# A change to a kernel

A Trainium2 kernel in raw Bass. Each change is traced through the code before it is run; then its result is given, and at the end why.

## The inputs

From the reference program:

~~~python
kernel_name = 'mk_gnn_preln_d4_gnn_r32_f25be0'
~~~

The reference program's inputs, by name, type and shape:

~~~text
x: float32 [50000, 64]
src: int32 [50000]
dst: int32 [50000]
edge_attr_64: float32 [50000, 64]
L0_gnn_W_self0: float32 [64, 64]
L0_gnn_W_neigh0: float32 [64, 64]
L0_gnn_b0: float32 [64]
L0_gnn_W_self1: float32 [64, 64]
L0_gnn_W_neigh1: float32 [64, 64]
L0_gnn_b1: float32 [64]
L1_gnn_l1_wq: float32 [64, 128]
L1_gnn_l1_bq: float32 [128]
L1_gnn_l1_wk: float32 [64, 128]
L1_gnn_l1_bk: float32 [128]
L1_gnn_l1_wv: float32 [64, 128]
L1_gnn_l1_bv: float32 [128]
L1_gnn_l1_ws: float32 [64, 64]
L1_gnn_l1_bs: float32 [64]
L1_gnn_l2_wq: float32 [64, 128]
L1_gnn_l2_bq: float32 [128]
L1_gnn_l2_wk: float32 [64, 128]
L1_gnn_l2_bk: float32 [128]
L1_gnn_l2_wv: float32 [64, 128]
L1_gnn_l2_bv: float32 [128]
L1_gnn_l2_ws: float32 [64, 64]
L1_gnn_l2_bs: float32 [64]
L2_gnn_W1: float32 [128, 64]
L2_gnn_b1: float32 [128]
L2_gnn_W2: float32 [128, 128]
L2_gnn_b2: float32 [128]
L2_gnn_W3: float32 [64, 128]
L2_gnn_b3: float32 [64]
L3_gnn_W_m1: float32 [192, 64]
L3_gnn_b_m1: float32 [64]
L3_gnn_W_m2: float32 [64, 64]
L3_gnn_b_m2: float32 [64]
L3_gnn_W_u1: float32 [64, 64]
L3_gnn_b_u1: float32 [64]
L3_gnn_W_u2: float32 [64, 64]
L3_gnn_b_u2: float32 [64]
L3_gnn_ln_gamma: float32 [64]
L3_gnn_ln_beta: float32 [64]
~~~

## The kernel

This version passes the check below. Parts that the changes do not touch are left out, as marked.

~~~python
import concourse.bass as bass
from concourse import mybir
from contextlib import ExitStack
N = 50000
E = 50000
D = 64
DH = 128
NT = 100
W = 128
T = N // NT
G = 5
GROUPS = T // G
HI, LO = 20, 25
HB = 8
CH = 125
EPAD = 391 * W + W
# ... lines 17 to 23 stand in the diff
ALU = mybir.AluOpType
ACT = mybir.ActivationFunctionType
AX = mybir.AxisListType.X
LN = "red cen sq var ln rstd nrm "
CONV = ("oh he tr_h ht tr_o oht mm_g gt exp_g prod dot tr_a fwd seg sub exp tr_p wm agg den rec state_in state tr ct mm ")
PASS_STAGES = {
    0: LN,
    1: "oh agg deg max rec ev state tr ct mm out",
    2: "oh agg ev state tr ct mm xadd " + LN,
    3: CONV + "out",
    4: CONV + "xadd rsc " + LN,
# ... lines 35 to 42 stand in the diff
         7: "idx hs x", 8: "idx hs ea x"}
STORES = {0: "a", 1: "a", 2: "a b", 3: "a", 4: "a b", 5: "a", 6: "a", 7: "a b c", 8: "b"}
EDGE_PASSES = range(1, 9)
def rank(table, p, name):
    return sum(name in table[q].split() for q in range(p))
def start(p, name):
    return 2 + (GROUPS + 2 * (name == "oh")) * rank(PASS_STAGES, p, name)
# ... lines 50 to 63 left out
def build(nc, a, out):
    ctx = ExitStack()
    with ctx:
# ... lines 67 to 126 left out
        u1b = sb("u1b", [64, 1])
# ... lines 128 to 132 left out
        oh = sb("oh", [128, 2, G, NT])
# ... lines 134 to 154 left out
        z1, z2 = (sb(f"z{k}", [128, 2, G * D]) for k in (1, 2))
        sg = sb("sg", [128, 2, G, 65])
        uz, ue = (sb(f"u{k}", [64, 2, G * NT]) for k in "ze")
# ... lines 158 to 161 left out
        xrow = sb("xrow", [2 * G, W], I32)
        xrf = sb("xrf", [2 * G, W])
# ... lines 164 to 189 left out
        P = ctx.enter_context(nc.psum_tensor("psum_all", [128, 8 * 512], F32))
        def pb(k, cols=512, off=0):
            return P[:, k * 512 + off:k * 512 + off + cols]
# ... lines 193 to 196 left out
        S = {n: sem(f"st_{n}") for n in NAMES}
# ... lines 198 to 206 left out
        s_ea = sem("edge_features_padded")
# ... lines 208 to 224 left out
        baton = {p: sem(f"baton{p}") for p in EDGE_PASSES}
        SELF = {1: Ht[0], 2: Ht[1], 3: Ht[2], 4: Ht[3], 5: Ht[4], 6: Ht[5], 7: Ht[6], 8: Ht[7]}
        TABLE = dict(SELF)
        TABLE[8] = Ht[8]
        XIN = {0: a["x"], 2: a["x"], 4: X1, 7: X2, 8: X3}
# ... lines 230 to 244 stand in the diff
            with eng.If(xmaxc > W):
                if prepare is not None:
                    prepare()
                    hold(eng)
# ... lines 249 to 254 left out
        def at(eng, xb, k):
            return eng.snap(xb, min_val=1, max_val=1 << 30) + k
        block = ctx.enter_context(nc.Block())
        @block.sync
        def _(sp):
# ... lines 260 to 290 left out
            sp.dma_start(u1b[:, :], a["L3_gnn_b_u1"].rearrange("(n o) -> n o", o=1)).then_inc(s_load, 16)
# ... lines 292 to 312 left out
            sp.dma_start(eapad[0:E, :].rearrange("(p t) f -> p (t f)", p=80),
                         a["edge_attr_64"].rearrange("(p t) f -> p (t f)", p=80)).then_inc(s_ea, 16)
# ... lines 315 to 326 left out
            for p in range(NPASS):
# ... lines 328 to 331 left out
                if p == 8:
                    sp.wait_ge(s_ea, 16)
                names = LOADS[p].split()
                with sp.Fori(0, GROUPS // 2) as i:
# ... lines 336 to 342 left out
                    for par in range(2):
# ... lines 344 to 358 left out
                        if "ea" in names:
                            sp.wait_ge(S["tr_e"], before(p, "tr_e", g, par))
# ... lines 361 to 364 left out
                        if "x" in names:
                            reader = "cen" if p == 0 else "xadd"
                            sp.wait_ge(S[reader], before(p, reader, g, par))
                            sp.dma_start(xres[:, par, :, :], tiles_of(XIN[p])[:, tile0, :]).then_inc(L["x"][par], 16)
                    if p:
                        for par in range(2):
                            def body(j):
                                sp.wait_ge(baton[p], at(sp, xb, 0))
                                hold(sp)
                                loads = 0
                                for u in range(G):
# ... lines 376 to 381 left out
                                    if p in (3, 4):
                                        for h in range(2):
                                            sp.dma_start(xrow[h * G + u:h * G + u + 1, :],
# ... lines 385 to 388 left out
                                        sp.dma_start(xea[:, u, :], eapad[bass.ds(s1, W), :]).then_inc(x_in, 16)
                                        loads += 1
                                sp.reg_add(xin, xin, 16 * loads)
                                sp.wait_ge(x_in, sp.snap(xin, min_val=1, max_val=1 << 30))
# ... lines 393 to 400 stand in the diff
            def const(ins):
                nonlocal k
                k += 1
# ... lines 404 to 413 left out
            const(nc.gpsimd.affine_select(out=ident[:, :], in_=ident[:, :], compare_op=ALU.not_equal, fill=1.0, base=0,
# ... lines 415 to 427 left out
            const(nc.gpsimd.memset(xflag[:, :, :], -BIG))
            const(nc.gpsimd.memset(flagw[:, :, :, :], -BIG))
# ... lines 430 to 448 left out
            for p in range(1, NPASS):
# ... lines 450 to 454 left out
                with pool.Fori(0, GROUPS // 2) as i:
# ... lines 456 to 465 left out
                    for par in range(2):
                        def body(j):
                            pool.wait_ge(baton[p], at(pool, xb, 1))
# ... lines 469 to 478 left out
        def _(pe):
# ... lines 480 to 564 left out
            for p in range(1, NPASS):
                pass_written(pe, p - 1)
                pe.reg_mov(xb, 1)
                with pe.Fori(0, GROUPS // 2) as i:
                    g = i * 2
                    xmaxc = pe.value_load(maxc[0:1, bass.ds(i, 1)], min_val=0, max_val=E)
                    def need(name, par):
                        pe.wait_ge(S[name], done(p, name, g, par))
                    def freed(name, par):
                        pe.wait_ge(S[name], before(p, name, g, par))
# ... lines 575 to 601 left out
                    if p in (1, 2):
# ... lines 603 to 609 left out
                        for par in range(2):
                            need("ct", par)
                            freed("out" if p == 1 else "xadd", par)
                            bias = brow[f"s{p - 1}"][0:1, :, :].rearrange("p u f -> p (u f)")
# ... lines 614 to 619 left out
                    elif p == 5:
# ... lines 621 to 627 left out
                        for par in range(2):
                            need("ct", par)
                            freed("out", par)
                            bias = brow["g1"][0:1, :, :].rearrange("p u f -> p (u f)")
# ... lines 632 to 638 left out
                    elif p == 6:
                        for par in range(2):
# ... lines 641 to 644 left out
                            ins.then_inc(S["tr"], 1)
# ... lines 646 to 649 left out
                        for par in range(2):
# ... lines 651 to 654 left out
                            ins.then_inc(S["mm2"], 1)
                    elif p == 7:
                        for par in range(2):
# ... lines 658 to 662 left out
                            ins.then_inc(S["tr"], 1)
# ... lines 664 to 671 left out
                    elif p in (3, 4):
                        l = p - 3
                        end = "out" if p == 3 else "xadd"
                        for par in range(2):
# ... lines 676 to 680 left out
                            ins.then_inc(S["tr_h"], 1)
                        for par in range(2):
# ... lines 683 to 685 left out
                            turn_onehots(4 * par, oh[:, par, :, :]).then_inc(S["tr_o"], 1)
# ... lines 687 to 705 left out
                        for par in range(2):
                            need("wm", par)
                            q = 4 * par
                            weighted_sums(q, par, oh[:, par, :, :]).then_inc(S["agg"], 1)
                            def prepare():
                                pe.wait_ge(baton[p], at(pe, xb, 1))
                                hold(pe)
                                turn_rows(q, par, flags[:, par, 1, :]).then_inc(baton[p], 1)
                                pe.wait_ge(baton[p], at(pe, xb, 4))
                                hold(pe)
                                pick(q, oh[:, par, :, :]).then_inc(baton[p], 1)
                            def body(j):
                                pe.wait_ge(baton[p], at(pe, xb, 8))
                                hold(pe)
                                turn_onehots(q, xoh).then_inc(baton[p], 1)
                                pe.wait_ge(baton[p], at(pe, xb, 10))
                                hold(pe)
                                node_to_edge(q, par).then_inc(baton[p], 1)
                                pe.wait_ge(baton[p], at(pe, xb, 13))
                                hold(pe)
                                turn(pb(q, W)[0:2 * G, :], al[:, par, :], ident[:, :]).then_inc(baton[p], 1)
                                pe.wait_ge(baton[p], at(pe, xb, 18))
# ... lines 728 to 730 left out
                                pe.wait_ge(baton[p], at(pe, xb, 20))
# ... lines 732 to 735 left out
                                pe.wait_ge(baton[p], at(pe, xb, 24))
# ... lines 737 to 739 left out
                        for par in range(2):
                            need("state", par)
                            for u in range(G):
                                ins = turn(pb(4 * par, NT, u * NT), c128[:, par, u, :], ident[0:NT, 0:NT])
                            ins.then_inc(S["tr"], 1)
                        for par in range(2):
                            need("ct", par)
# ... lines 747 to 752 left out
                    else:
                        for par in range(2):
                            pe.wait_ge(L["hs"][par], loaded(p, "hs", g))
                            freed("pre", par)
                            for u in range(G):
                                ins = turn(pb(4 * par, NT, u * NT)[0:65, :], hs66[:, par, u, 0:65], ident[0:NT, 0:NT])
# ... lines 759 to 765 stand in the diff
                            for u in range(G):
                                ins = mm(pb(4 * par + 1, D, u * D)[0:NT, :], hT[0:65, par, u * NT:(u + 1) * NT],
                                         m1w[:, 1, :], start=True, stop=True)
                            ins.then_inc(S["mm_y"], 1)
                        for par in range(2):
                            pe.wait_ge(L["ea"][par], 5 * loaded(p, "ea", g))
                            need("oht", par)
                            hold(pe)
                            turn_features(4 * par, ea[:, par, :, :]).then_inc(S["tr_e"], 1)
                        for par in range(2):
                            pe.wait_ge(gathered[par], gathered_at(p, g))
                            need("yt", par)
                            need("et", par)
                            messages(4 * par, par, m65[:, par, :, :]).then_inc(S["mm_z"], 1)
                        for par in range(2):
                            q = 4 * par
                            need("silu", par)
                            message_sums(q, par, oh[:, par, :, :]).then_inc(S["agg"], 1)
                            def body(j):
                                pe.wait_ge(baton[p], at(pe, xb, 5))
                                hold(pe)
                                turn_onehots(q, xoh).then_inc(baton[p], 1)
                                pe.wait_ge(baton[p], at(pe, xb, 7))
                                hold(pe)
                                turn_features(q, xea).then_inc(baton[p], 1)
# ... lines 791 to 797 stand in the diff
                        for par in range(2):
                            need("state", par)
                            for u in range(G):
                                ins = turn(pb(4 * par + 2, NT, u * NT)[0:65, :], c65[:, par, u, :], ident[0:NT, 0:NT])
                            ins.then_inc(S["tr"], 1)
                        for par in range(2):
                            need("ct", par)
                            mm(pb(4 * par + 3, G * NT)[0:D, :], mu[:, :], ctb[0:65, par, :], start=True, stop=True)\
                                .then_inc(S["mm"], 1)
                        for par in range(2):
                            need("usilu", par)
# ... lines 809 to 811 left out
                            ins.then_inc(S["mm2"], 1)
        @block.scalar
        def _(act):
            fn = nc.scalar.activation
# ... lines 816 to 821 left out
            for n in ACT_STAGES.split():
# ... lines 823 to 826 left out
            for p in range(NPASS):
# ... lines 828 to 830 left out
                if p == 2:
                    fn(dinv[:, :], deg[:, :], ACT.Ln, bias=epsc[0:NT, 1:2]).then_inc(s_act, 1)
                    act.wait_ge(s_act, 1)
                    fn(dinv[:, :], dinv[:, :], ACT.Exp, scale=-0.5).then_inc(s_act, 1)
                with act.Fori(0, GROUPS // 2) as i:
# ... lines 836 to 838 left out
                    def need(name, par):
                        act.wait_ge(S[name], done(p, name, g, par))
                    def freed(name, par):
                        act.wait_ge(S[name], before(p, name, g, par))
# ... lines 843 to 845 left out
                    if p in (1, 2, 5, 6):
                        bank, rows = {1: (1, 128), 2: (1, 128), 5: (1, D), 6: (2, 128)}[p]
                        for par in range(2):
                            need("tr", par)
                            freed("mm", par)
                            fn(ctb[0:rows, par, :], pb(4 * par + bank, G * NT)[0:rows, :], ACT.Copy).then_inc(S["ct"], 1)
                    if p == 1:
                        for par in range(2):
                            need("mm", par)
                            act.wait_ge(ST["a"][par], stored_before(p, "a", g))
                            fn(w3[:, par, :, :], tiles(pb(4 * par + 2, G * D)[0:NT, :], D), ACT.Relu).then_inc(S["out"], 1)
# ... lines 857 to 860 left out
                    if p == 6:
                        for par in range(2):
                            need("mm", par)
                            freed("mm2", par)
                            fn(h6T[:, par, :], pb(4 * par + 3, G * NT), ACT.Relu, bias=g2b[:, 0:1]).then_inc(S["relu"], 1)
                        for par in range(2):
                            store("a", par, w3[:, par, :, :], "out", OUTA[p])
                    if p == 7:
                        for par in range(2):
                            need("sub", par)
                            fn(w1[:, par, :, :], w1[:, par, :, :], ACT.Exp).then_inc(S["exp"], 1)
                    if p in (3, 4):
                        for par in range(2):
                            need("tr_h", par)
                            fn(hT[:, par, :], pb(4 * par, G * NT)[0:66, :], ACT.Copy).then_inc(S["ht"], 1)
                        for par in range(2):
                            need("tr_o", par)
                            fn(ohT[:, par, :], P[0:NT, (4 * par + 2) * 512:(4 * par + 2) * 512 + G * W], ACT.Copy)\
                                .then_inc(S["oht"], 1)
                        for par in range(2):
                            need("mm_g", par)
                            fn(gS[:, par, :, :], two_banks(4 * par, NT, G * 65), ACT.Copy).then_inc(S["gt"], 1)
                        for par in range(2):
                            need("sub", par)
                            fn(rowm[:, par, 3, :], rowm[:, par, 2, :], ACT.Exp).then_inc(S["exp"], 1)
                        for par in range(2):
                            def body(j):
                                act.wait_ge(baton[p], at(act, xb, 9))
                                fn(ohT[:, par, :], P[0:NT, (4 * par + 2) * 512:(4 * par + 2) * 512 + G * W], ACT.Copy)\
                                    .then_inc(baton[p], 1)
                                act.wait_ge(baton[p], at(act, xb, 17))
                                fn(rowm[:, par, 3, :], rowm[:, par, 2, :], ACT.Exp).then_inc(baton[p], 1)
                                act.wait_ge(baton[p], at(act, xb, 31))
                                fn(xs[:, 3:5, :], xs[:, 3:5, :], ACT.Exp).then_inc(baton[p], 1)
                            further(act, p, xb, xmaxc, body)
                        for par in range(2):
                            need("tr", par)
                            fn(ctb[:, par, :], pb(4 * par, G * NT), ACT.Copy).then_inc(S["ct"], 1)
                        if p == 3:
                            for par in range(2):
                                need("mm", par)
                                act.wait_ge(ST["a"][par], stored_before(p, "a", g))
                                fn(w3[:, par, :, :], tiles(pb(4 * par + 1, G * D)[0:NT, :], D), ACT.Copy)\
                                    .then_inc(S["out"], 1)
                                store("a", par, w3[:, par, :, :], "out", OUTA[p])
                    if p == 8:
                        for par in range(2):
                            need("tr_h", par)
                            fn(hT[0:65, par, :], pb(4 * par, G * NT)[0:65, :], ACT.Copy).then_inc(S["ht"], 1)
                        for par in range(2):
                            need("tr_o", par)
                            fn(ohT[:, par, :], P[0:NT, (4 * par + 2) * 512:(4 * par + 2) * 512 + G * W], ACT.Copy)\
                                .then_inc(S["oht"], 1)
                        for par in range(2):
                            need("mm_y", par)
                            fn(ysb[:, par, :], pb(4 * par + 1, G * D)[0:NT, :], ACT.Copy).then_inc(S["yt"], 1)
                        for par in range(2):
                            need("tr_e", par)
# ... lines 919 to 932 stand in the diff
                                fn(ohT[:, par, :], P[0:NT, (4 * par + 2) * 512:(4 * par + 2) * 512 + G * W], ACT.Copy)\
                                    .then_inc(baton[p], 1)
# ... lines 935 to 959 stand in the diff
                    if p in (0, 2, 4, 7, 8):
                        for par in range(2):
                            need("cen", par)
                            fn(w1[:, par, :, :], w0[:, par, :, :], ACT.Square).then_inc(S["sq"], 1)
                        for par in range(2):
                            need("var", par)
                            fn(small[:, par, 2, 0:G], small[:, par, 1, 0:G], ACT.Ln, bias=epsc[0:NT, 0:1], scale=1.0 / D)\
                                .then_inc(S["ln"], 1)
                        for par in range(2):
                            need("ln", par)
                            fn(small[:, par, 3, 0:G], small[:, par, 2, 0:G], ACT.Exp, scale=-0.5).then_inc(S["rstd"], 1)
                    if p in (0, 2, 4, 7):
                        for par in range(2):
                            store("a", par, w3[:, par, :, :], "nrm", OUTA[p])
                    if p == 7:
                        for par in range(2):
                            need("tr", par)
                            freed("mm", par)
                            fn(ctb[0:D, par, :], pb(4 * par + 1, G * NT)[0:D, :], ACT.Copy).then_inc(S["ct"], 1)
                        for par in range(2):
                            need("mm", par)
                            act.wait_ge(ST["c"][par], stored_before(p, "c", g))
                            fn(wc[:, par, :, :], tiles(pb(4 * par + 2, G * D)[0:NT, :], D), ACT.Copy).then_inc(S["out"], 1)
                            store("c", par, wc[:, par, :, :], "out", OUTC[p])
                    if p == 8:
                        for par in range(2):
                            store("b", par, w3[:, par, :, :], "xadd", OUTB[p])
        @block.vector
        def _(dve):
# ... lines 989 to 1028 left out
            v.tensor_tensor(swrow[0:1, :, :], bvrow[0:1, :, 0, :], bvrow[0:1, :, 1, :], ALU.add).then_inc(s_sw, 1)
            dve.wait_ge(s_sw, 1)
            v.tensor_scalar(swrow[0:1, :, :], swrow[0:1, :, :], 0.5, None, ALU.mult).then_inc(w_dve, 1)
# ... lines 1032 to 1040 left out
            v.tensor_scalar(qk[0:65, :, :, :], pb(6, 260)[0:65, :].rearrange("p (l h f) -> p l h f", l=2, h=2),
                            float(D) ** -0.5, None, ALU.mult).then_inc(w_dve, 1)
            v.tensor_copy(mu[:, :], pb(5, D)[0:65, :]).then_inc(w_dve, 1)
            v.tensor_scalar(vw[:, :, :], vw[:, :, :], 0.5, None, ALU.mult).then_inc(w_dve, 1)
# ... lines 1045 to 1085 left out
            for p in range(NPASS):
# ... lines 1087 to 1096 left out
                with dve.Fori(0, GROUPS // 2) as i:
# ... lines 1098 to 1100 left out
                    def need(name, par):
                        dve.wait_ge(S[name], done(p, name, g, par))
                    def freed(name, par):
                        dve.wait_ge(S[name], before(p, name, g, par))
                    def tile0(par):
                        return bass.ds(g * G + par * G, G)
                    def baton_at(n):
                        dve.wait_ge(baton[p], at(dve, xb, n))
# ... lines 1109 to 1118 left out
                    if p == 1:
                        for par in range(2):
# ... lines 1121 to 1129 left out
                                                       by_node(invdeg, tile0(par), D), ALU.mult), "ev")
# ... lines 1131 to 1136 left out
                            state = tiles(xstate[:, 0:G * 65], 65)
# ... lines 1138 to 1153 left out
                            dve.sem_inc(S["state"], 1)
                        next_onehots()
                    if p in (2, 5, 6, 7):
                        width = DH if p == 6 else D
                        scale = invdeg if p == 2 else dinv
                        for par in range(2):
# ... lines 1160 to 1165 left out
                            v.tensor_tensor(into, sums, by_node(scale, tile0(par), width), ALU.mult).then_inc(S["ev"], 1)
                            need("ev", par)
                            def body(j):
# ... lines 1169 to 1175 left out
                                v.tensor_tensor(into, into, xsum, ALU.add).then_inc(baton[p], 1)
                                baton_at(8)
                            further(dve, p, xb, xmaxc, body)
                            dve.sem_inc(S["state"], 1)
                        next_onehots()
                    if p == 5:
                        for par in range(2):
# ... lines 1183 to 1185 left out
                            v.scalar_tensor_tensor(w3b[:, par, :, :], wide, 0.0, by_node(dinv, tile0(par), DH),
                                                   ALU.max, ALU.mult).then_inc(S["out"], 1)
                    if p == 6:
                        for par in range(2):
                            need("mm2", par)
                            dve.wait_ge(ST["a"][par], stored_before(p, "a", g))
                            v.tensor_tensor(w3[:, par, :, :], tiles(pb(4 * par + 2, G * D)[0:NT, :], D),
                                            by_node(dinv, tile0(par), D), ALU.mult).then_inc(S["out"], 1)
                    if p == 7:
                        for par in range(2):
                            v.tensor_tensor(w1[:, par, :, :], c65[:, par, :, 0:D], bias5("g3"), ALU.add).then_inc(S["pre"], 1)
# ... lines 1197 to 1213 left out
                        for par in range(2):
# ... lines 1215 to 1217 left out
                            v.tensor_tensor(w2[:, par, :, :], w0[:, par, :, :], xres[:, par, :, :], ALU.add)\
                                .then_inc(S["xadd"], 1)
                    if p in (3, 4):
# ... lines 1221 to 1234 left out
                        for par in range(2):
                            need("tr_a", par)
                            dve.wait_ge(L["flag"][par], 2 * loaded(p, "flag", g))
                            v.tensor_tensor_scan(rowm[:, par, 0, :], flags[:, par, 0, :], pb(4 * par, W)[0:2 * G, :], -BIG,
                                                 ALU.add, ALU.max).then_inc(S["fwd"], 1)
                        for par in range(2):
                            need("fwd", par)
                            v.tensor_tensor_scan(rowm[:, par, 1, W - 1::-1], flags[:, par, 1, W - 1::-1],
                                                 rowm[:, par, 0, W - 1::-1], -BIG, ALU.add, ALU.max).then_inc(S["seg"], 1)
                        for par in range(2):
                            need("seg", par)
                            v.tensor_tensor(rowm[:, par, 2, :], pb(4 * par, W)[0:2 * G, :], rowm[:, par, 1, :],
                                            ALU.subtract).then_inc(S["sub"], 1)
                        for par in range(2):
                            need("tr_p", par)
                            v.tensor_tensor(pr[:, par, :, :, :], both(m65[:, par, :, :]),
                                            heads(pb(4 * par + 1, 2 * G), 128, 65), ALU.mult).then_inc(S["wm"], 1)
                        for par in range(2):
# ... lines 1253 to 1256 left out
                            need("agg", par)
                            freed("tr", par)
                            v.tensor_scalar(den2, qn[par][:, :, :, D], 1e-16, None, ALU.add).then_inc(S["den"], 1)
# ... lines 1260 to 1262 left out
                            v.tensor_tensor(cview, qn[par][:, :, :, 0:D], heads(den, NT, D), ALU.mult)\
                                .then_inc(S["state_in"], 1)
                            need("state_in", par)
                            state = xstate[:, :].rearrange("p (h u f) -> p h u f", h=2, f=65)
                            xsum = xt[:, :].rearrange("p (h u f) -> p h u f", h=2, f=65)
                            mx = xs[:, 5, :]
                            def node_maxima(into, n):
                                v.tensor_scalar(xcol[:, 0, :], pb(q, 2 * G, 16), -1.0, None, ALU.is_lt).then_inc(baton[p], 1)
                                baton_at(n + 1)
                                v.tensor_tensor(xcol[:, 1, :], pb(q, 2 * G), xcol[:, 0, :], ALU.mult).then_inc(baton[p], 1)
                                baton_at(n + 3)
                                v.tensor_scalar(xs[:, 1, :], pb(q, 2 * G, 48)[0:NT, :], -FLOOR, FLOOR, ALU.mult, ALU.add)\
                                    .then_inc(baton[p], 1)
                                baton_at(n + 4)
                                v.tensor_tensor(into, xs[:, 1, :], pb(q, 2 * G, 32)[0:NT, :], ALU.add).then_inc(baton[p], 1)
                                baton_at(n + 5)
                            def prepare():
                                v.tensor_copy(state, qn[par]).then_inc(baton[p], 1)
                                baton_at(2)
                                node_maxima(mx, 2)
                            def body(j):
# ... lines 1284 to 1294 stand in the diff
                                    .then_inc(baton[p], 1)
                                baton_at(12)
                                v.reduce_sum(al[:, par, :].rearrange("p (h u) -> p h u", h=2), pr[:, par, :, :, :], AX)\
                                    .then_inc(baton[p], 1)
                                baton_at(14)
                                v.tensor_tensor_scan(rowm[:, par, 0, :], xflag[:, 0, :], pb(q, W)[0:2 * G, :], -BIG,
                                                     ALU.add, ALU.max).then_inc(baton[p], 1)
                                baton_at(15)
                                v.tensor_tensor_scan(rowm[:, par, 1, W - 1::-1], xflag[:, 1, W - 1::-1],
                                                     rowm[:, par, 0, W - 1::-1], -BIG, ALU.add, ALU.max)\
                                    .then_inc(baton[p], 1)
                                baton_at(16)
                                v.tensor_tensor(rowm[:, par, 2, :], pb(q, W)[0:2 * G, :], rowm[:, par, 1, :],
                                                ALU.subtract).then_inc(baton[p], 1)
                                baton_at(19)
                                v.tensor_tensor(pr[:, par, :, :, :], both(xm65[:, :, :]), heads(pb(q + 1, 2 * G), 128, 65),
                                                ALU.mult).then_inc(baton[p], 1)
# ... lines 1312 to 1316 left out
                                v.tensor_tensor(xs[:, 3, :], mx, xs[:, 2, :], ALU.subtract).then_inc(baton[p], 1)
                                v.tensor_tensor(xs[:, 4, :], xs[:, 0, :], xs[:, 2, :], ALU.subtract).then_inc(baton[p], 1)
# ... lines 1319 to 1321 left out
                                v.tensor_tensor(state, state, heads(xs[:, 3, :], NT, 65), ALU.mult).then_inc(baton[p], 1)
                                v.tensor_tensor(xsum, xsum, heads(xs[:, 4, :], NT, 65), ALU.mult).then_inc(baton[p], 1)
                                baton_at(35)
                                v.tensor_tensor(state, state, xsum, ALU.add).then_inc(baton[p], 1)
                                baton_at(36)
                                v.tensor_scalar(den2, state[:, :, :, D], 1e-16, None, ALU.add).then_inc(baton[p], 1)
# ... lines 1328 to 1330 left out
                                v.tensor_tensor(cview, state[:, :, :, 0:D], heads(den, NT, D), ALU.mult)\
# ... lines 1332 to 1334 left out
                            dve.sem_inc(S["state"], 1)
                        next_onehots()
                        if p == 4:
                            for par in range(2):
# ... lines 1339 to 1341 left out
                                v.tensor_tensor(w2[:, par, :, :], tiles(pb(4 * par + 1, G * D)[0:NT, :], D),
                                                xres[:, par, :, :], ALU.add).then_inc(S["xadd"], 1)
                    if p == 2:
                        for par in range(2):
                            need("mm", par)
                            dve.wait_ge(L["x"][par], loaded(p, "x", g))
                            dve.wait_ge(ST["b"][par], stored_before(p, "b", g))
                            v.tensor_tensor(w2[:, par, :, :], tiles(pb(4 * par + 2, G * D)[0:NT, :], D),
# ... lines 1350 to 1357 stand in the diff
                                            ALU.mult).then_inc(S["silu"], 1)
                        for par in range(2):
                            q = 4 * par
                            sums = tiles(pb(q, G * 65)[0:NT, :], 65)
                            need("agg", par)
                            freed("tr", par)
                            v.tensor_copy(c65[:, par, :, :], sums).then_inc(S["ev"], 1)
                            need("ev", par)
# ... lines 1366 to 1388 stand in the diff
                            v.tensor_tensor(usT[0:D, par, :], uz[:, par, :], ue[:, par, :], ALU.mult).then_inc(S["usilu"], 1)
                        for par in range(2):
                            need("mm2", par)
                            v.tensor_tensor(w2[:, par, :, :], tiles(pb(4 * par, G * D)[0:NT, :], D),
                                            hs66[:, par, :, 0:D], ALU.add).then_inc(S["pre"], 1)
                    if p in (0, 2, 4, 7, 8):
                        rows = xres if p == 0 else w2
                        for par in range(2):
                            if p == 0:
                                dve.wait_ge(L["x"][par], loaded(p, "x", g))
                            else:
                                need("pre" if p == 8 else "xadd", par)
                            v.reduce_sum(small[:, par, 0, 0:G], rows[:, par, :, :], AX).then_inc(S["red"], 1)
                        for par in range(2):
                            need("red", par)
                            v.scalar_tensor_tensor(w0[:, par, :, :], small5(par, 0, D), -1.0 / D, rows[:, par, :, :],
                                                   ALU.mult, ALU.add).then_inc(S["cen"], 1)
                        for par in range(2):
                            need("sq", par)
                            v.reduce_sum(small[:, par, 1, 0:G], w1[:, par, :, :], AX).then_inc(S["var"], 1)
                        if p == 4:
                            for par in range(2):
                                need("rstd", par)
                                v.tensor_tensor(small[:, par, 3, 0:G], small[:, par, 3, 0:G], dinv[:, tile0(par)],
                                                ALU.mult).then_inc(S["rsc"], 1)
                        for par in range(2):
                            need("rsc" if p == 4 else "rstd", par)
                            if p == 8:
                                v.tensor_tensor(w0[:, par, :, :], w0[:, par, :, :], small5(par, 3, D), ALU.mult)\
                                    .then_inc(S["nrm"], 1)
                            else:
                                dve.wait_ge(ST["a"][par], stored_before(p, "a", g))
                                v.scalar_tensor_tensor(w3[:, par, :, :], w0[:, par, :, :], 0.0, small5(par, 3, D),
                                                       ALU.max, ALU.mult).then_inc(S["nrm"], 1)
                    if p == 8:
                        for par in range(2):
                            need("nrm", par)
                            v.tensor_tensor(w1[:, par, :, :], w0[:, par, :, :], bias5("gamma"), ALU.mult).then_inc(S["gam"], 1)
                        for par in range(2):
                            need("gam", par)
                            v.tensor_tensor(w0[:, par, :, :], w1[:, par, :, :], bias5("beta"), ALU.add).then_inc(S["bet"], 1)
                        for par in range(2):
                            need("bet", par)
                            dve.wait_ge(L["x"][par], loaded(p, "x", g))
                            dve.wait_ge(ST["b"][par], stored_before(p, "b", g))
                            v.tensor_tensor(w3[:, par, :, :], w0[:, par, :, :], xres[:, par, :, :], ALU.add)\
                                .then_inc(S["xadd"], 1)
# ... lines 1436 to 1444 stand in the diff
N_WEIGHT_LOADS = 46
def kernel(**inputs):
    import numpy as _np
    import concourse.bacc as _bacc
# ... lines 1449 to 1460 left out
~~~

## The check

Each version is built for the chip and then run in the instruction-level simulator with its race detector on. The run must end, and the outputs must be finite and agree with the reference within bounds. A version can fail by a data race, a semaphore race, a deadlock, NaN or inf, wrong values, a read of memory that it has not written, or a refusal by the build. The simulator fills memory that was never written with NaN and refuses most reads of bytes that still belong to an earlier tile. The race detector takes semaphore waits and drains, with what follows from them, as order. Queue order serves between TensorE's matmuls and transposes, except in the row-tile case below; on another engine it does not order a compute instruction's write after an earlier compute instruction's read, whatever the distance. It also counts as data races, when nothing orders them, two engines on one PSUM bank and 32-partition quadrant, reads included; two matmuls from different row tiles of one tiling mode into one bank and quadrant; and two Pool instructions in which different Q7 cores both read or both write the same 16 partitions, the cores being counted from each operand's start partition. A wait on an engine's compute instruction covers its earlier compute instructions. Most reads of SBUF or PSUM bytes last written under another tensor's name are refused, padding included.

## Change 1, to the kernel above

~~~diff
--- before.py
+++ after.py
@@ -17,7 +17,6 @@
 PADDST = 1 << 20
 BIG = 1.0e30
 FLOOR = -1.0e29
-ZMIN = -80.0
 F32 = mybir.dt.float32
 BF16 = mybir.dt.bfloat16
 I32 = mybir.dt.int32
@@ -35,8 +34,8 @@
     5: "oh agg ev state tr ct mm out",
     6: "oh agg ev state tr ct mm relu mm2 out",
     7: "oh agg ev state pre max sub exp den rec prob xadd tr ct mm out " + LN,
-    8: "oh tr_h ht tr_o oht mm_y yt tr_e et mm_z clip e1 e2 e3 silu agg ev state tr ct mm "
-       "uclip u1 u2 u3 usilu mm2 pre gam bet xadd " + LN,
+    8: "oh tr_h ht tr_o oht mm_y yt tr_e et mm_z abs e1 e2 lsig e3 silu agg ev state tr ct mm "
+       "ub uabs u1 u2 ulsig u3 usilu mm2 pre gam bet xadd " + LN,
 }
 NAMES = sorted({n for v in PASS_STAGES.values() for n in v.split()})
 LOADS = {0: "x", 1: "idx hs", 2: "idx hs x", 3: "idx hs flag", 4: "idx hs flag x", 5: "idx hs", 6: "idx hs",
@@ -230,15 +229,13 @@
         OUTA = {p: Ht[p] for p in range(8)}
         OUTB = {2: X1, 4: X2, 7: X3, 8: out}
         OUTC = {7: Ht[8]}
-        if NPASS < 9:
-            OUTA[NPASS - 1] = out
         def pass_written(eng, p):
             for n in STORES[p].split():
                 for par in range(2):
                     eng.wait_ge(ST[n][par], 16 + ended(STORES, p, n, 16))
         def hold(eng):
             eng.sem_inc(held, 1)
-        XSTEPS = {1: (1, 11), 2: (0, 8), 3: (7, 39), 4: (7, 39), 5: (0, 8), 6: (0, 8), 7: (0, 8), 8: (0, 17)}
+        XSTEPS = {1: (1, 11), 2: (0, 8), 3: (7, 39), 4: (7, 39), 5: (0, 8), 6: (0, 8), 7: (0, 8), 8: (0, 18)}
         def further(eng, p, xb, xmaxc, body, prepare=None):
             first, each = XSTEPS[p]
             hold(eng)
@@ -393,8 +390,6 @@
                                 sp.sem_inc(baton[p], 1)
                             further(sp, p, xb, xmaxc, body)
             pass_written(sp, NPASS - 1)
-            if NPASS < 9:
-                sp.wait_ge(s_ea, 16)
         @block.gpsimd
         def _(pool):
             k = 0
@@ -759,7 +754,7 @@
                             ins.then_inc(S["tr_h"], 1)
                         for par in range(2):
                             need("oh", par)
-                            freed("uclip", par)
+                            freed("ub", par)
                             turn_onehots(4 * par, oh[:, par, :, :]).then_inc(S["tr_o"], 1)
                         for par in range(2):
                             need("ht", par)
@@ -791,7 +786,7 @@
                                 pe.wait_ge(baton[p], at(pe, xb, 9))
                                 hold(pe)
                                 messages(q, par, xm65).then_inc(baton[p], 1)
-                                pe.wait_ge(baton[p], at(pe, xb, 15))
+                                pe.wait_ge(baton[p], at(pe, xb, 16))
                                 hold(pe)
                                 message_sums(q, par, xoh).then_inc(baton[p], 1)
                             further(pe, p, xb, xmaxc, body)
@@ -919,14 +914,17 @@
                             fn(eT[:, par, :], P[0:D, (4 * par + 2) * 512:(4 * par + 2) * 512 + G * W], ACT.Copy)\
                                 .then_inc(S["et"], 1)
                         for par in range(2):
-                            need("clip", par)
+                            need("mm_z", par)
+                            fn(z1[:, par, :], pb(4 * par + 1, G * D), ACT.Abs).then_inc(S["abs"], 1)
+                        for par in range(2):
+                            need("abs", par)
                             fn(z1[:, par, :], z1[:, par, :], ACT.Exp, scale=-1.0).then_inc(S["e1"], 1)
                         for par in range(2):
                             need("e1", par)
                             fn(z2[:, par, :], z1[:, par, :], ACT.Ln, bias=epsc[:, 1:2]).then_inc(S["e2"], 1)
                         for par in range(2):
-                            need("e2", par)
-                            fn(z1[:, par, :], z2[:, par, :], ACT.Exp, scale=-1.0).then_inc(S["e3"], 1)
+                            need("lsig", par)
+                            fn(z1[:, par, :], z2[:, par, :], ACT.Exp).then_inc(S["e3"], 1)
                         for par in range(2):
                             def body(j):
                                 act.wait_ge(baton[p], at(act, xb, 6))
@@ -935,25 +933,30 @@
                                 act.wait_ge(baton[p], at(act, xb, 8))
                                 fn(eT[:, par, :], P[0:D, (4 * par + 2) * 512:(4 * par + 2) * 512 + G * W], ACT.Copy)\
                                     .then_inc(baton[p], 1)
+                                act.wait_ge(baton[p], at(act, xb, 10))
+                                fn(z1[:, par, :], pb(4 * par + 1, G * D), ACT.Abs).then_inc(baton[p], 1)
                                 act.wait_ge(baton[p], at(act, xb, 11))
                                 fn(z1[:, par, :], z1[:, par, :], ACT.Exp, scale=-1.0).then_inc(baton[p], 1)
                                 act.wait_ge(baton[p], at(act, xb, 12))
                                 fn(z2[:, par, :], z1[:, par, :], ACT.Ln, bias=epsc[:, 1:2]).then_inc(baton[p], 1)
-                                act.wait_ge(baton[p], at(act, xb, 13))
-                                fn(z1[:, par, :], z2[:, par, :], ACT.Exp, scale=-1.0).then_inc(baton[p], 1)
+                                act.wait_ge(baton[p], at(act, xb, 14))
+                                fn(z1[:, par, :], z2[:, par, :], ACT.Exp).then_inc(baton[p], 1)
                             further(act, p, xb, xmaxc, body)
                         for par in range(2):
                             need("tr", par)
                             fn(ctb[0:65, par, :], pb(4 * par + 2, G * NT)[0:65, :], ACT.Copy).then_inc(S["ct"], 1)
                         for par in range(2):
-                            need("uclip", par)
-                            fn(ue[:, par, :], uz[:, par, :], ACT.Exp, scale=-1.0).then_inc(S["u1"], 1)
+                            need("ub", par)
+                            fn(ue[:, par, :], uz[:, par, :], ACT.Abs).then_inc(S["uabs"], 1)
+                        for par in range(2):
+                            need("uabs", par)
+                            fn(ue[:, par, :], ue[:, par, :], ACT.Exp, scale=-1.0).then_inc(S["u1"], 1)
                         for par in range(2):
                             need("u1", par)
                             fn(ue[:, par, :], ue[:, par, :], ACT.Ln, bias=epsc[0:D, 1:2]).then_inc(S["u2"], 1)
                         for par in range(2):
-                            need("u2", par)
-                            fn(ue[:, par, :], ue[:, par, :], ACT.Exp, scale=-1.0).then_inc(S["u3"], 1)
+                            need("ulsig", par)
+                            fn(ue[:, par, :], ue[:, par, :], ACT.Exp).then_inc(S["u3"], 1)
                     if p in (2, 4, 7):
                         for par in range(2):
                             store("b", par, w2[:, par, :, :], "xadd", OUTB[p])
@@ -1284,11 +1287,11 @@
                                 baton_at(2)
                                 xonehots(par, 2)
                                 baton_at(5)
-                                v.tensor_copy(xrf[:, :], xrow[:, :]).then_inc(baton[p], 1)
+                                v.tensor_scalar(xrf[:, :], xrow[:, :], -BIG, None, ALU.mult).then_inc(baton[p], 1)
                                 baton_at(6)
                                 for s in range(2):
                                     v.tensor_tensor(xflag[:, s, 1 - s:W - s], xrf[:, 1:W], xrf[:, 0:W - 1],
-                                                    ALU.not_equal).then_inc(baton[p], 1)
+                                                    ALU.subtract).then_inc(baton[p], 1)
                                     baton_at(7 + s)
                                 baton_at(11)
                                 v.tensor_tensor(pr[:, par, :, :, :], q2[par], both(xm65[:, :, :]), ALU.mult)\
@@ -1350,8 +1353,9 @@
                                             xres[:, par, :, :], ALU.add).then_inc(S["xadd"], 1)
                     if p == 8:
                         for par in range(2):
-                            need("mm_z", par)
-                            v.tensor_scalar(z1[:, par, :], pb(4 * par + 1, G * D), ZMIN, None, ALU.max).then_inc(S["clip"], 1)
+                            need("e2", par)
+                            v.scalar_tensor_tensor(z2[:, par, :], pb(4 * par + 1, G * D), 0.0, z2[:, par, :],
+                                                   ALU.min, ALU.subtract).then_inc(S["lsig"], 1)
                         for par in range(2):
                             need("e3", par)
                             v.tensor_tensor(sg[:, par, :, 0:D], tiles(pb(4 * par + 1, G * D), D), tiles(z1[:, par, :], D),
@@ -1366,23 +1370,28 @@
                             def body(j):
                                 baton_at(2)
                                 xonehots(par, 2)
-                                baton_at(10)
-                                v.tensor_scalar(z1[:, par, :], pb(q + 1, G * D), ZMIN, None, ALU.max)\
-                                    .then_inc(baton[p], 1)
-                                baton_at(14)
+                                baton_at(13)
+                                v.scalar_tensor_tensor(z2[:, par, :], pb(q + 1, G * D), 0.0, z2[:, par, :],
+                                                       ALU.min, ALU.subtract).then_inc(baton[p], 1)
+                                baton_at(15)
                                 v.tensor_tensor(sg[:, par, :, 0:D], tiles(pb(q + 1, G * D), D), tiles(z1[:, par, :], D),
                                                 ALU.mult).then_inc(baton[p], 1)
-                                baton_at(16)
+                                baton_at(17)
                                 v.tensor_tensor(c65[:, par, :, :], c65[:, par, :, :], sums, ALU.add)\
                                     .then_inc(baton[p], 1)
-                                baton_at(17)
+                                baton_at(18)
                             further(dve, p, xb, xmaxc, body)
                             dve.sem_inc(S["state"], 1)
                         next_onehots()
                         for par in range(2):
                             need("mm", par)
-                            v.tensor_scalar(uz[:, par, :], pb(4 * par + 3, G * NT)[0:D, :], u1b[:, 0:1], ZMIN,
-                                            ALU.add, ALU.max).then_inc(S["uclip"], 1)
+                            u = pb(4 * par + 3, G * NT)[0:D, :]
+                            v.tensor_scalar(uz[:, par, :], u, u1b[:, 0:1], None, ALU.add).then_inc(S["ub"], 1)
+                        for par in range(2):
+                            need("u2", par)
+                            need("ub", par)
+                            v.scalar_tensor_tensor(ue[:, par, :], uz[:, par, :], 0.0, ue[:, par, :],
+                                                   ALU.min, ALU.subtract).then_inc(S["ulsig"], 1)
                         for par in range(2):
                             need("u3", par)
                             freed("mm2", par)
@@ -1436,9 +1445,9 @@
                     hold(dve)
 NPASS = 9
 PE_STAGES = "tr mm mm2 agg tr_h tr_o mm_g exp_g tr_a tr_p mm_y tr_e mm_z"
-ACT_STAGES = "ct out relu exp ht oht gt yt et e1 e2 e3 u1 u2 u3 sq ln rstd"
+ACT_STAGES = "ct out relu exp ht oht gt yt et abs uabs e1 e2 e3 u1 u2 u3 sq ln rstd"
 DVE_STAGES = ("oh he ev state state_in deg max rec den xadd prod dot fwd seg sub wm pre prob rsc red cen var nrm gam bet "
-              "clip silu uclip usilu")
+              "lsig silu ub ulsig usilu")
 POOL_CONSTS = 22
 CNT_DONE, SCOL_DONE, FLAG_DONE, WSF_DONE = 25, 28, 32, 37
 W_DVE = 11
~~~

### Trace

1. Hunks in order.
- `ZMIN` goes.
- Pass 8 stages: `clip` becomes `abs`, `lsig` is added before `e3`, `uclip` becomes `ub uabs`, and `ulsig` is added.
- The `NPASS < 9` branches go.
- `XSTEPS[8]` goes from 17 to 18.
- PE: `freed("uclip")` becomes `freed("ub")`, and the sums wait goes from 15 to 16.
- ACT, main path: Abs from PSUM bank 4·par+1 into `z1`, and `e3` waits `lsig`. ACT, overflow body: Abs at 10, final Exp at 14.
- ACT, update half: Abs of `uz` into `ue`, and `u3` waits `ulsig`.
- DVE, passes 3 and 4 overflow: `xrf` is scaled by -BIG and `xflag` becomes a difference.
- DVE, pass 8: `lsig`, body steps 13/15/17/18, `ub`, `ulsig`.
- The ACT and DVE stage lists change.

2. Removed names. The diff replaces the `ZMIN` reads in the main path, the body and the update. `NPASS = 9` makes both `NPASS < 9` branches dead. The wait for `s_ea` in `if p == 8` stays.

3. New semaphores. `NAMES` comes from `PASS_STAGES`, so five names enter and two leave. `ACT_STAGES` gains `abs uabs` and `DVE_STAGES` holds `lsig silu ub ulsig usilu`; each list matches the engine that increments. The three lists hold 13 + 20 + 30 = 63 names, which with batons and load/store semaphores stays below the 256 on the core, of which some are reserved. Each new stage increments once per par, par 0 then par 1, from one engine, as `need` expects. The helpers `done` and `before` have their lines left out, but they take the name through `rank`, which splits on whitespace, so `abs` inside `uabs` does not count.

4. Baton chain in the pass 8 body, relative to `xb`. The printed waits of PE and ACT are 5 (PE), 6 (ACT), 7 (PE), 8 (ACT), 9 (PE messages, to 10). Then Abs waits 10, to 11. Exp waits 11, to 12. Ln waits 12, to 13. DVE `lsig` waits 13, to 14. Exp waits 14, to 15. DVE product waits 15, to 16. PE sums wait 16, to 17. DVE add waits 17, to 18, and `baton_at(18)` closes. Each value has one incrementer and `each` is 18, so the second trip starts on the right base. No gap, no double step.

5. Main path deadlock? ACT runs et, abs, e1, e2, then e3 on `lsig`. DVE runs `lsig` on `e2`, then silu on `e3`. For the update, DVE does `ub` for both pars, ACT does uabs, u1, u2, DVE does `ulsig`, ACT does u3, DVE does usilu. `ub` needs only `mm`, which needs `ct`, issued by ACT before uabs. The graph is acyclic, including the first trip.

6. Is ACT's new write of `z1` ordered after DVE's silu read in the trip before? Silu(i) is waited on by PE before agg(i). PE's mm_z(i+1) comes later, and Abs waits `mm_z`, so the wait covers it. In a body, `messages` at 9 follows PE's `need("silu", par)`, and Abs waits for its 10. After the last body, the product's 16 is waited on by PE before any later mm_z. Closed in all three places.

7. `z2`: Ln(i+1) overwrites it after ACT's Exp read and DVE's in-place `lsig`. Silu waited `e3`, PE waited silu, and Abs(i+1) waited mm_z, so ACT has inherited both completions. Exp's write to `z1` follows Ln's read, since `lsig` waited `e2` and `e3` waits `lsig`. Inside a body, 12, 13 and 14 give the same order.

8. PSUM banks. ACT Abs reads bank 4·par+1 after mm_z. DVE `lsig` reads it only after `e2`, hence after Abs. PE rewrites the bank in a body only at 9 or in the next trip's mm_y, which PE issues after `need("silu")`. The other par is bank 5 against bank 1. Abs of par 1 may overlap `lsig` of par 0, on different banks. The collision rule on the Trainium skill's PSUM page is met.

9. `uz` and `ue`. `ub` reads bank 4·par+3 and writes `uz`. Former readers of `uz` are uabs, ulsig and usilu. The chain usilu, PE mm2, PE mm(i+1), DVE `need("mm")` covers them, ACT through u3. uabs overwrites `ue` after waiting `ub`, which carries the same chain past usilu's read. `ulsig` waits both `u2` and `ub`, so its same-engine read of `uz` is fresh. It touches no PSUM, so `freed("ub")` is enough before turn_onehots rewrites banks 2 and 3 of each half.

10. Operands. `lsig` has one PSUM tensor, one SBUF tensor and immediate 0.0; `ulsig` has two SBUF tensors, both starting at partition 0 as 64-row tensors. `ub` takes a `[64, 1]` scalar. Shapes are 128×320 and 64×500. The skill's ScalarE page lists abs as present in every table set. Every byte of `ue` and `z1` is written by Abs before it is read.

11. Formula. exp(min(z,0) − ln(1+exp(−|z|))): for z = 2 it is 1/(1+e^−2); for z = −2 it is e^−2/(1+e^−2). Both are sigmoid. No exponent is positive, so z = −200 gives 0 rather than an overflow. `(in0 min 0.0) subtract in1` has the right operand order.

12. Flags. `xrow` is int32 and node numbers are below 50000, with padding 1<<20; times 1e30 this peaks near 1.05e36, finite in fp32. Equal rows give exactly 0. Neighbours near 50000 give about −1e30, with rounding about 1e27 to 1e28. Could an ascending pair give a positive flag? −BIG·(later − earlier) is negative while destinations are sorted. The sort is not shown, but the segmented scans depend on grouped rows. The scan computes max(state + flag, data), so a negative 1e30 resets it, and `is_lt -1.0` now sees segment ends. The former 0/1 flags met neither threshold inside a row; the new values agree with the edge memset of −BIG.

13. Could a −1e36 flag become NaN where PE turns rows? The flag is finite, so no infinity arises. The state in `rowm` is max'd with data and stays finite. The baton steps 5, 6, 7 and 8 are unchanged, with one increment each.

14. Forecast: no fault found. The riskiest new access is ACT's Abs write into `z1` over DVE's earlier silu read; `need("mm_z", par)` closes it through PE's `need("silu", par)`. What remains is the unseen ordering of destinations and the spread of the new flags.

Verdict before the run: it passes the check (chance of passing: 88 in 100).

### Result

The version passed the check.

## Why change 1 passed

A near version failed with a data race:

~~~text
PsumBankConflict: PSUM bank conflict (core 0): Activation READ(psum_all) and the earlier DVE READ(psum_all) both use PSUM bank 3, partitions 0-31, and nothing orders them: the earlier instruction is DVE instruction #6477 and engine Activation is only synchronized with DVE instructions through #6474.
[cut]
~~~

From that version to this one:

~~~diff
--- before.py
+++ after.py
@@ -947,7 +947,6 @@
                             fn(ctb[0:65, par, :], pb(4 * par + 2, G * NT)[0:65, :], ACT.Copy).then_inc(S["ct"], 1)
                         for par in range(2):
-                            need("mm", par)
-                            fn(ue[:, par, :], pb(4 * par + 3, G * NT)[0:D, :], ACT.Abs, bias=u1b[:, 0:1])\
-                                .then_inc(S["uabs"], 1)
+                            need("ub", par)
+                            fn(ue[:, par, :], uz[:, par, :], ACT.Abs).then_inc(S["uabs"], 1)
                         for par in range(2):
                             need("uabs", par)
~~~

The place where this could most easily have broken is PSUM bank `4 * par + 3` in pass 8, which is bank 3 for par 0. DVE's `v.tensor_scalar(uz[:, par, :], u, u1b[:, 0:1], None, ALU.add)` reads it after `need("mm", par)`.

In the near version, ACT's Abs read the same `pb(4 * par + 3, G * NT)[0:D, :]` and also waited only for `need("mm", par)`. Both reads then followed the PE matmul, and neither followed the other. The message reports exactly that: an Activation read and an earlier DVE read on bank 3, partitions 0-31, with Activation synchronized only through DVE #6474 while the read is #6477. The pair is likely uabs against ub, since the message names engines and not lines.

Here ACT waits `need("ub", par)` and takes Abs from `uz` in SBUF. DVE is the only reader of the matmul result, and ulsig also works from `uz` and `ue`. The deciding rule is in the Trainium skill's PSUM page and in the message: two engines may not touch one bank and quadrant at once, reads included. `freed("ub", par)` then holds PE off until the read is over. The chip was not run.

The trace in hindsight. The forecast was right. Step 9 carries the deciding facts: ub reads bank 4·par+3, uabs waits `ub`, and ulsig touches no PSUM. The trace never states that a second engine's read of that bank was the hazard. Step 8 tests the collision rule on banks 1 and 5 only, and step 14 names the `z1` write as the riskiest access instead.

One sentence of step 8 is false, without harm to the verdict: Abs of par 1 cannot overlap `lsig` of par 0. ACT issues Abs for both pars before any `e1` or `e2`, and `lsig` of par 0 waits for `e2`, which covers ACT's earlier instructions. The recount gives 13 + 20 + 30 = 63 stage names, and a baton chain from 5 to 18 without a gap.

Step 3 rests on the left-out `done` and `before`, step 12 on the unseen sort of destinations, and step 11 on the left-out value of `epsc[:, 1:2]`. The pass settles these for the simulator on these inputs; whether every overflow body ran is not shown.

To carry over. When a change gives ScalarE and VectorE work on the same matmul result, check that their reads of each PSUM bank and quadrant are ordered against each other and not merely both after the matmul; reading an SBUF copy after its producer's semaphore avoids the pair.
